# A change to a kernel

A Trainium2 kernel in raw Bass. Each change is traced through the code before it is run; then its result is given, and at the end why.

## The inputs

From the reference program:

~~~python
kernel_name = 'mk_decoder_preln_d2_seqx_r8_2ca469'
~~~

The reference program's inputs, by name, type and shape:

~~~text
x: float32 [8, 256, 256]
ctx_2048: float32 [8, 64, 256]
mask_BxSx4224_bf0: bool [8, 256, 528]
L0_attn_wq: float32 [256, 256]
L0_attn_bq: float32 [256]
L0_attn_wk: float32 [256, 256]
L0_attn_bk: float32 [256]
L0_attn_wv: float32 [256, 256]
L0_attn_bv: float32 [256]
L0_attn_wo: float32 [256, 256]
L0_attn_bo: float32 [256]
L0_xattn_wq: float32 [256, 256]
L0_xattn_wk: float32 [256, 256]
L0_xattn_wv: float32 [256, 256]
L0_xattn_wo: float32 [256, 256]
L0_ffn_router_weight: float32 [8, 256]
L0_ffn_w_in: float32 [8, 1024, 256]
L0_ffn_w_out: float32 [8, 256, 512]
L0_ffn_bias: float32 [256]
L1_attn_Wq: float32 [16, 256, 16]
L1_attn_bq: float32 [16, 16]
L1_attn_Wk: float32 [4, 256, 16]
L1_attn_bk: float32 [4, 16]
L1_attn_Wv: float32 [4, 256, 16]
L1_attn_bv: float32 [4, 16]
L1_xattn_Wq: float32 [256, 256]
L1_xattn_bq: float32 [256]
L1_xattn_Wkv: float32 [256, 512]
L1_xattn_bkv: float32 [512]
L1_xattn_Wp: float32 [256, 256]
L1_xattn_bp: float32 [256]
L1_ffn_w_router: float32 [256, 16]
L1_ffn_we1: float32 [16, 256, 128]
L1_ffn_we3: float32 [16, 256, 128]
L1_ffn_we2: float32 [16, 128, 256]
L1_ffn_ws1: float32 [256, 512]
L1_ffn_ws3: float32 [256, 512]
L1_ffn_ws2: float32 [512, 256]
~~~

## The kernel

This version passes the check below. Parts that the changes do not touch are left out, as marked.

~~~python
from contextlib import ExitStack
import numpy as np
import concourse.bass as bass
from concourse import mybir
F32 = mybir.dt.float32
BF = mybir.dt.bfloat16
I32 = mybir.dt.int32
ALU = mybir.AluOpType
ACT = mybir.ActivationFunctionType
AX = mybir.AxisListType.X
MAGIC = 12582912.0
BIG = 3.0e38
LN255 = float(np.log(255.0))
B, S, D, H, T = 8, 256, 256, 16, 16
class Signals:
# ... lines 16 to 20 left out
    def up(self, kind, *ix, by=1):
        if kind not in self.sem:
            self.sem[kind] = self.ctx.enter_context(self.nc.semaphore("s_" + kind))
        n = self.count.get(kind, 0) + by
        self.count[kind] = n
        if self.building:
            assert self.value[(kind, *ix)] == n, (kind, ix)
        else:
            assert (kind, *ix) not in self.value, (kind, ix)
            self.value[(kind, *ix)] = n
        return self.sem[kind], by
    def landing(self, kind, *ix):
        return self.up(kind, *ix, by=16)
    def at(self, kind, *ix):
        if any(type(i) is int and i < 0 for i in ix):
            return None
        if not self.building:
            return None
        return kind, self.value[(kind, *ix)]
class Queue:
    def __init__(self, e, sig, own):
        self.e, self.sig, self.seen, self.own, self.n = e, sig, {}, own, 0
    def wait_ge(self, *events):
        for ev in events:
            if ev is None:
                continue
            kind, v = ev
            if self.seen.get(kind, 0) < v:
                self.seen[kind] = v
                self.e.wait_ge(self.sig.sem[kind], v)
    def step(self):
        self.n += 1
        return self.sig.up(self.own, self.n)
    def chain(self):
        return self.sig.at(self.own, self.n) if self.n else None
class Tally:
# ... lines 57 to 60 left out
    iota = dma_start = indirect_dma_start = then_inc = wait_ge = same
    def value_load(self, *a, **k):
        return 0
class Banks:
    def __init__(self, sig):
        self.sig, self.of = sig, {}
# ... lines 67 to 73 left out
        before, self.until[b] = self.until[b], until
        self.of[key] = b
        return b, [self.sig.at(*k) for k in before]
def bc(ap, dim, n):
    shape = list(ap.shape)
    ix = tuple(slice(None) for _ in range(dim)) + (None,)
    return ap[ix].to_broadcast(shape[:dim] + [n] + shape[dim:])
def heads(ap, d):
    return ap.rearrange("p (h d) -> p h d", d=d)
def halves(ap):
    return ap.rearrange("p (k n) -> p k n", k=2)
class Work:
    def __init__(self, region, at, end):
        self.region, self.n, self.end = region, at, end
    def __call__(self, n, dt=F32):
        a = self.n
        self.n += n
        assert self.n <= self.end, (self.n, self.end)
        v = self.region[:, a:a + n]
        return v if dt is F32 else v.bitcast(dt)
def decoder(nc, I, out):
    with ExitStack() as ctx:
        sig = Signals(nc, ctx)
        up, landing, at = sig.up, sig.landing, sig.at
        banks = Banks(sig)
        def sb(name, shape, dt=F32):
            return ctx.enter_context(nc.sbuf_tensor(name, shape, dt))
# ... lines 101 to 104 left out
        xn = sb("xn", [128, 2, D])
        st = sb("st", [128, T, 6])
# ... lines 107 to 112 left out
        slotc = sb("slotc", [128, 1])
# ... lines 114 to 117 left out
        aux = sb("aux", [128, 1024])
        W = sb("W", [128, 24576])
        ctxT = sb("ctxT", [128, 2, 512])
# ... lines 121 to 137 stand in the diff
        win0, wout0 = halves(W[:, 0:16384]), W[:, 16384:24576]
        we13, we2 = halves(W[:, 0:8192]), W[:, 8192:12288]
        ws13, ws2 = halves(W[:, 12288:14336]), W[:, 14336:15360].rearrange("p (c n) -> p c n", c=4)
        w_r1 = halves(W[:, 15360:15392])
# ... lines 142 to 153 stand in the diff
        def rows_of(name):
            return I[name].rearrange("(k p) n -> p k n", p=128)
        def spread(name):
            v = I[name]
            return bass.AP(v.tensor, v.offset, [[0, 128]] + [list(p) for p in v.ap])
# ... lines 159 to 163 left out
        def x_ready(s, t):
            return [at("x" if t < 2 else "x1" if t < 8 else "x2", 0) if s == 0 else None,
                    at("x_a0", t) if s == 1 else None, at("x_c0", t) if s == 2 else None,
                    at("x_e", 0, t, 1) if s == 3 else None, at("x_a1", t) if s == 4 else None,
                    at("x_c1", t) if s == 5 else None]
        def xnT_read(s, p):
# ... lines 170 to 175 stand in the diff
            q.wait_ge(*x_ready(s, t))
            e.bn_stats(st[:, t, :], x[:, t, :]).then_inc(*q.step())
# ... lines 178 to 184 left out
        def ln_norm1(q, s, t, base=()):
# ... lines 186 to 197 left out
        def ln_norm(q, s, p, base=()):
# ... lines 199 to 217 left out
        def router_mms(q, L, p, ring):
            NE, w = (8, w_r0) if L == 0 else (16, w_r1)
# ... lines 220 to 224 left out
        def router_copy(q, L, p):
            NE = 8 if L == 0 else 16
# ... lines 227 to 229 left out
        def ends(s):
            if s == 0:
                return []
            if s == 1:
                return [at("x_a0", T - 1), at("f1t", 0, B - 1, 1), at("ps2", 0, B - 1, 3, 2), at("pv", 0, B - 1, 3),
                        at("consts", "all")]
            if s == 2:
                return [at("x_c0", T - 1), *ends(1)]
            if s == 3:
                return [at("down", 0, 38), at("u_t", 0, 38), at("up", 0, 38), at("x_t", 0, 38), at("x_b0", T - 1)] + y_stored(0)
# ... lines 240 to 249 stand in the diff
                    g.pop(0)
                n -= 1
        class Attention:
            def __init__(self, L):
# ... lines 254 to 258 left out
                if L == 0:
                    qk = [wb(2048) for _ in range(6)]
# ... lines 261 to 282 left out
                self.DQ = nc.dram_tensor(f"q_parts{L}", (2, 3, 128, 512), BF, kind="Internal").ap()
                self.DK = nc.dram_tensor(f"k_parts{L}", (2, 3, self.KR, 512 if L == 0 else 256), BF, kind="Internal").ap()
# ... lines 285 to 294 left out
            def beside(self, i, u, kv):
# ... lines 296 to 549 left out
            def scalar(self, q):
                L = self.L
                kv = [kv_scalar(q) if L == 1 else mix_scalar(q)]
# ... lines 553 to 581 left out
            def pool_fin2(self, q, b, j):
                t = 2 * b + j
                q.wait_ge(*x_ready(0, t), at("w_o0", "b"), at("xn", 0, t))
# ... lines 585 to 597 stand in the diff
                q.wait_ge(q.chain())
# ... lines 599 to 601 left out
                kv = [kv_pool(q)] if L == 1 else []
                for i in range(-2, B + 1):
                    if i >= 1:
                        for j in range(2):
# ... lines 606 to 614 stand in the diff
            def sp_rows(self, q):
# ... lines 616 to 621 left out
            def sp_stack(self, q, b):
# ... lines 623 to 629 left out
                def rows(D, c, n):
# ... lines 631 to 637 left out
            def sp_max(self, q, b):
                L, qs, NA = self.L, self.qs[b % 3], self.NA
                q.wait_ge(at("mT", L, b))
                for c in range(3):
                    q.e.dma_start(qs[NA + c:NA + c + 1, :, :], self.mT[16 * c:16 * c + 16, :]).then_inc(*landing("mrow", L, b, c))
            def sync(self, q, beside):
# ... lines 644 to 649 stand in the diff
                    if i + 1 < B:
                        if i + 1 >= 0:
                            self.sp_max(q, i + 1)
        def mix_tensor(q, ring):
# ... lines 654 to 689 left out
        class Cross0:
# ... lines 691 to 759 left out
            def vector(self, q):
                e, sm = q.e, self.sm
                q.wait_ge(*ends(1))
                for i in range(2):
# ... lines 764 to 769 stand in the diff
                        o, ps = 8 * j + 16 * (b % 2), PS[banks.of["c0s", b, j]][:, 0:320]
                        q.wait_ge(at("c0_s", b, j), *ends(1))
                        e.tensor_reduce(sm[:, o:o + 1], ps, AX, ALU.max).then_inc(*q.step())
# ... lines 773 to 800 left out
            def scalar(self, q):
                e, sm = q.e, self.sm
                self.act_front(q, 0)
                for b in range(B):
# ... lines 805 to 819 left out
                    if b:
# ... lines 821 to 826 stand in the diff
                        ln_pow(q, 2, b - 1)
                    if b + 2 < B:
                        ln_pow(q, 1, b + 2)
                    if b + 1 < B:
# ... lines 831 to 845 stand in the diff
                self.Sel, self.Ia, self.v8, self.w8, self.rep = te(wr), te(wr), te(wr, 8), te(wr, 8), te(wr, 8)
                self.selb = wr(T * NE // 2, BF).rearrange("p (t e) -> p t e", e=NE)
                self.cb = wr((T + 1) * NE // 2, BF).rearrange("p (t e) -> p t e", e=NE)
                self.base1 = wr(NE)
                self.idx = te(wr, K).bitcast(I32)
                self.G, self.Ib = te(wk), te(wk)
# ... lines 852 to 880 stand in the diff
                self.rsh, self.rso = (1, 2, 3, 4), (5, 6, 7)
                self.row_max = NE * RS
# ... lines 883 to 885 left out
            def pe_slots(self, q):
                L, NT, NC, HD = self.L, self.NT, self.NC, self.HD
# ... lines 888 to 930 left out
            def y_by(self, s):
                return "y_d" if self.L == 1 or s % 2 else "y_a"
            def pe_rank(self, q, p, ring):
                L, NE = self.L, self.NE
# ... lines 935 to 938 left out
                q.e.matmul(PS[b][:, 0:2 * NE], oneb[:, :], self.cb[:, 2 * p:2 * p + 2, :].rearrange("p t e -> p (t e)"),
# ... lines 940 to 946 stand in the diff
                router_mms(q, L, B - 1, self.rl)
                steps(shared, 2)
# ... lines 949 to 953 left out
                b, free = banks.take(self.rl, ("row", L), [("plan", L, "offs")])
                q.wait_ge(at("plan", L, "col"), *free)
# ... lines 956 to 962 stand in the diff
                    ba, fa = banks.take(self.rsh, ("sh_a", blk, c), [("sh_s", blk, c)])
                    q.wait_ge(at("xnT", 5, 2 * blk), at("xnT", 5, 2 * blk + 1), *self.w_in(), *fa)
                    pair_mms(q, PS[ba][:, :], [(ws13[:, k, 128 * c:128 * c + 128], xs[k]) for k in range(2)]).then_inc(*up("sh_a", blk, c))
                    yield
                    bb, fb = banks.take(self.rsh, ("sh_b", blk, c), [("sh_m", blk, c)])
                    q.wait_ge(*fb)
                    pair_mms(q, PS[bb][:, :], [(ws13[:, k, 512 + 128 * c:640 + 128 * c], xs[k]) for k in range(2)]).then_inc(*up("sh_b", blk, c))
                    yield
                for i in range(4):
                    bk, free = banks.take(self.rso, ("sh_o", 4 * blk + i), [("x_s", 4 * blk + i)])
                    q.wait_ge(at("sh_m", blk, 3), *free)
                    mm = pair_mms(q, PS[bk][:, 0:256], [(self.sU[c][:, 128 * i:128 * i + 128], ws2[:, c, :]) for c in range(4)])
                    mm.then_inc(*up("sh_o", 4 * blk + i))
                    yield
            def tensor(self, q):
# ... lines 978 to 985 stand in the diff
                for i in range(self.NE):
                    e.memset(self.base1[:, i:i + 1], float(RS * i + 1)).then_inc(*q.step())
                e.memset(self.cb[:, 0, :], 0.0).then_inc(*q.step())
                e.memset(self.rep, BIG).then_inc(*up("rep", L))
            def dve_rank_a(self, q, p):
                L, e, K, Sel, v8, rep, lg = self.L, q.e, self.K, self.Sel, self.v8, self.rep, Lg[self.L]
                ts = slice(2 * p, 2 * p + 2)
# ... lines 993 to 1011 left out
            def dve_rank_b(self, q, p):
                L, e, Ia, w8 = self.L, q.e, self.Ia, self.w8
                ts = slice(2 * p, 2 * p + 2)
# ... lines 1015 to 1022 left out
                for t in (2 * p, 2 * p + 1):
# ... lines 1024 to 1037 stand in the diff
                def do(inst):
                    inst.then_inc(*q.step())
# ... lines 1040 to 1046 stand in the diff
                steps([self.dve_rank_b(q, B - 1)], 99)
                ce, cf, endt = self.ce, self.cf, self.endt
                q.wait_ge(at("tot", L), *self.base())
# ... lines 1050 to 1056 left out
                cu, ot, s = endt, cf, 1
                while s < NE:
                    e.tensor_tensor(ot[:, s:NE], cu[:, s:NE], cu[:, 0:NE - s], ALU.add).then_inc(*q.step())
# ... lines 1060 to 1068 stand in the diff
                e.tensor_scalar(col[:, 0:1], col[:, 0:1], NE - 1.0, 1024.0 if L == 0 else 256.0, ALU.min, ALU.mult).then_inc(*q.step())
                do(e.tensor_scalar(ce, ce, -128.0, float(RS), ALU.mult, ALU.add))
                do(e.tensor_tensor(cv, cv, ce, ALU.mult))
                do(e.tensor_reduce(col[:, 1:2], cv, AX, ALU.add))
                e.scalar_tensor_tensor(out=col[:, 1:2], in0=slotc[:, :], scalar=128.0, in1=col[:, 1:2], op0=ALU.mult, op1=ALU.add).then_inc(
                    *up("plan", L, "col"))
                steps(shared)
# ... lines 1076 to 1094 stand in the diff
                G, Sel, Ia, Ib, v8, w8, lg = self.G, self.Sel, self.Ia, self.Ib, self.v8, self.w8, Lg[L]
                e.tensor_tensor(lg, lg, v8[:, :, 0:1].to_broadcast([128, T, NE]), ALU.subtract).then_inc(*up("lg_d", L))
# ... lines 1097 to 1111 left out
                for j in range(K):
# ... lines 1113 to 1116 left out
                    e.tensor_tensor(Ib, Ib, G, ALU.mult).then_inc(*q.step())
                    yield
# ... lines 1119 to 1161 stand in the diff
                    q.wait_ge(at("sh_s", blk, c), at("sh_b", blk, c), at("sh_o", 4 * blk - 1), *self.base())
                    q.e.tensor_tensor(self.sU[c], self.sS[c % 2], PS[banks.of["sh_b", blk, c]][:, :], ALU.mult).then_inc(*up("sh_m", blk, c))
# ... lines 1164 to 1176 stand in the diff
                                             in1=x[:, t, :], op0=ALU.mult, op1=ALU.add).then_inc(*up("x_e", L, t, j))
            def vector(self, q):
# ... lines 1179 to 1200 stand in the diff
                        q.e.activation(Lg[L], Lg[L], ACT.Exp).then_inc(*up("lg_e", L))
                    if i < NT:
# ... lines 1203 to 1205 left out
                    if 1 <= i <= NT:
                        s = i - 1
                        q.wait_ge(at("up", L, s), at("u_t", L, s - 2), *self.base())
                        q.e.activation(self.Ub[s % 2], PS[banks.of["up", L, s, 0]][:, 0:HD], ACT.Silu).then_inc(*up("silu", L, s))
# ... lines 1210 to 1217 stand in the diff
                    q.e.activation(self.sS[c % 2], PS[banks.of["sh_a", blk, c]][:, :], ACT.Silu).then_inc(*up("sh_s", blk, c))
                    yield
            def pool_scatter(self, q, p):
                L, K = self.L, self.K
                for t in (2 * p, 2 * p + 1):
                    for j in range(K):
                        q.wait_ge(at("idx", L, p), at("xn", self.ln, t))
                        q.e.indirect_dma_start(XS[L], bass.IndirectOffsetOnAxis(ap=self.idx[:, t, j:j + 1], axis=0),
                                               xall[L][:, t, :], None).then_inc(*landing("sc", L, t, j))
# ... lines 1227 to 1232 stand in the diff
                if L == 0:
                    q.wait_ge(*self.base())
                    q.e.memset(kM, 0.0).then_inc(*up("kM0"))
# ... lines 1236 to 1274 stand in the diff
        vT, vq = halves(kvw(1024)), halves(kvw(512, BF))
        def kv_base():
            return ends(3)
        def kv_tensor(q, ring):
# ... lines 1279 to 1310 left out
                e.tensor_tensor(kv_f, PS[banks.of["kv", c]][:, :], bkv, ALU.add).then_inc(*up("kv_f", c))
# ... lines 1312 to 1389 left out
        class Cross1:
# ... lines 1391 to 1512 left out
            def dve_on(self, q, t):
                q.wait_ge(at("c1_rs", t), at("c1_pv", 8 * t + 7), at("c1_ot", t - 1))
                q.e.tensor_tensor(heads(self.On, 16), heads(PS[7][:, 0:256], 16), bc(self.rs, 2, 16), ALU.mult).then_inc(*up("c1_On", t))
            def vector(self, q):
# ... lines 1517 to 1526 stand in the diff
                experts[1].dve_rank_init(q)
                queries, rank = [self.dve_queries(q, 0)], []
# ... lines 1529 to 1591 left out
            def pool_nb(self, q, t, h):
                q.wait_ge(at("c1_mx", t, h), at("c1_sq", t), at("c1_exp", t - 1, h))
                q.e.tensor_scalar(self.nb[:, h:h + 1], self.mm[:, h:h + 1], self.nsq[t % 2][:, h:h + 1], LN255, ALU.mult, ALU.add).then_inc(
# ... lines 1595 to 1603 stand in the diff
                        self.pool_nb(q, *self.unit(i - 1))
# ... lines 1605 to 1608 left out
                    if h == 11 and t < T:
                        q.wait_ge(at("x_a1", t), at("w_cr1", "bp"), at("xn", 4, t))
                        q.e.tensor_tensor(x[:, t, :], x[:, t, :], bp1, ALU.add).then_inc(*up("c1_xb", t))
                    if h in (12, 13) and self.ln4(t):
# ... lines 1613 to 1619 stand in the diff
        cross0, cross1 = Cross0(), Cross1()
        experts = [Experts(0), Experts(1)]
# ... lines 1622 to 1628 left out
        def vector_program(q):
# ... lines 1630 to 1633 left out
            e.tensor_copy(idb[:, :], W[:, 0:128]).then_inc(*q.step())
            e.tensor_copy(maskQ[:, :], W[:, 128:256]).then_inc(*q.step())
# ... lines 1636 to 1642 stand in the diff
            cross0.vector(q)
            experts[0].vector(q)
# ... lines 1645 to 1662 left out
        def sync_program(q):
            e = q.e
            xd, od = I["x"].rearrange("(t p) d -> p t d", p=128), out.rearrange("(t p) d -> p t d", p=128)
            def late(dst, src, *name):
                return lambda: e.dma_start(dst, src).then_inc(*landing(*name))
# ... lines 1668 to 1677 left out
            attention[0].sync(q, [
                [late(x[:, 8:16, :], xd[:, 8:16, :], "x2", 0)],
                [late(w_o0, rows_of("w_o0"), "w_o0", "w"), late(b_o0, spread("b_o0"), "w_o0", "b"),
# ... lines 1681 to 1720 stand in the diff
        for name, program in programs.items():
# ... lines 1722 to 1731 left out
def constants():
# ... lines 1733 to 1740 left out
        for _ in range(3):
# ... lines 1742 to 1749 left out
    rows = np.ones((15, H, S), np.float32)
# ... lines 1751 to 1793 left out
    I = {k: nc.dram_tensor(f"in_{k}", v.shape, mybir.dt.from_np(v.dtype), kind="ExternalInput").ap()
         for k, v in arrays.items()}
# ... lines 1796 to 1799 left out
~~~

## The check

Each version is built for the chip and then run in the instruction-level simulator with its race detector on. The run must end, and the outputs must be finite and agree with the reference within bounds. A version can fail by a data race, a semaphore race, a deadlock, NaN or inf, wrong values, a read of memory that it has not written, or a refusal by the build. The simulator fills memory that was never written with NaN and refuses most reads of bytes that still belong to an earlier tile.

## Change 1, to the kernel above

~~~diff
--- before.py
+++ after.py
@@ -121,17 +121,15 @@
         ctxNw = sb("ctxN", [128, 8 * D])
         ctxV, ctxQ = ctxNw[:, 0:1024].rearrange("p (c d) -> p c d", c=4), halves(ctxNw[:, 1024:2048])
         work = sb("work", [128, 9700])
-        SM = sb("SM", [128, 5392])
+        SM = sb("SM", [128, 5396])
         RS = 2048 + 128
-        XW = D + 8
-        XS = [nc.dram_tensor("xs_scratch0", (8 * RS + 128, D), F32, kind="Internal").ap(),
-              nc.dram_tensor("xs_scratch1", (16 * RS + 128, XW), F32, kind="Internal").ap()]
-        YS = [nc.dram_tensor("ys_scratch0", (39 * 128, D), F32, kind="Internal").ap(),
-              nc.dram_tensor("ys_scratch1", (512 + 4 * S * B, D), F32, kind="Internal").ap()]
+        XW, NYS = (D + 4, D + 8), (3, 6)
+        XS = [nc.dram_tensor(f"xs_scratch{L}", ((8, 16)[L] * RS + 128, XW[L]), F32, kind="Internal").ap() for L in range(2)]
+        YS = [nc.dram_tensor(f"ys_scratch{L}", (128 * NYS[L] + (2, 4)[L] * S * B, D), F32, kind="Internal").ap() for L in range(2)]
         small = Work(SM, 0, 5136)
-        w_att = [halves(small(1536)), halves(W[:, 18464:19232])]
-        b_qk = [small(4), W[:, 19232:19235]]
-        b_v = [small(256), W[:, 19235:19299]]
+        w_att = [halves(small(1536)), halves(work[:, 6700:7468])]
+        b_qk = [small(4), work[:, 7468:7471]]
+        b_v = [small(256), work[:, 7471:7535]]
         w_o0, b_o0 = halves(small(512)), small(256)
         w_xa, w_r0, b_m0 = halves(small(2048)), halves(small(16)), small(256)
         w_kq, w_vo = w_xa[:, :, 256:512], w_xa[:, :, 512:768]
@@ -142,12 +140,14 @@
         o = 15392
         wq1, wkv, wp1 = halves(W[:, o:o + 512]), halves(W[:, o + 512:o + 1536]), halves(W[:, o + 1536:o + 2048])
         bq1, bkv, bp1 = W[:, o + 2048:o + 2304], W[:, o + 2304:o + 2816], W[:, o + 2816:o + 3072]
-        zt256, sloti = SM[:, 5136:5392], work[:, 9364:9365].bitcast(I32)
-        xall = [work[:, 5604:9700].rearrange("p (t n) -> p t n", t=T), W[:, 19616:19616 + T * XW].rearrange("p (t n) -> p t n", t=T)]
-        zt1 = W[:, 19616 + T * XW:19616 + (T + 1) * XW]
-        yt = [W[:, 19616 + 4 * D * i:19616 + 4 * D * i + 4 * D] for i in range(4)]
+        sloti = work[:, 9364:9365].bitcast(I32)
+        xall = [work[:, 5540:5540 + T * XW[0]].rearrange("p (t n) -> p t n", t=T),
+                W[:, 19616:19616 + T * XW[1]].rearrange("p (t n) -> p t n", t=T)]
+        zt = [SM[:, 5136:5396], W[:, 19616 + T * XW[1]:19616 + (T + 1) * XW[1]]]
+        yt = [[SM[:, 4096:4608], SM[:, 4608:5120], ctxNw[:, 0:512], ctxNw[:, 512:1024]],
+              [W[:, 19616 + 4 * D * i:19616 + 4 * D * i + 4 * D] for i in range(4)]]
         ext_i, seq_i, seq = aux[:, 0:64].bitcast(I32), aux[:, 64:144].bitcast(I32), aux[:, 144:224]
-        Lg = [work[:, 5476:5604].rearrange("p (t n) -> p t n", t=T), ctxNw[:, 1608:1864].rearrange("p (t n) -> p t n", t=T)]
+        Lg = [aux[:, 312:440].rearrange("p (t n) -> p t n", t=T), ctxNw[:, 1608:1864].rearrange("p (t n) -> p t n", t=T)]
         kM = SM[:, 0:4096].bitcast(BF).rearrange("p (h n) -> p h n", h=H)
         Vq = ctxNw[:, 1024:1536].bitcast(BF).rearrange("p (c n) -> p c n", c=4)
         sv = ctxNw[:, 1536:1540]
@@ -170,6 +170,16 @@
             return [None, at("vv", 0, p), at("c0_s", p, 1), at("lg", 0, p), at("vv", 1, p), at("c1_q", 2 * p + 1)][s]
         def normed(s, t):
             return xall[0 if s == 2 else 1][:, t, 0:D] if s in (2, 5) else xn[:, t % 2, :]
+        def pool_numbers(q, L):
+            K = (2, 4)[L]
+            q.wait_ge(*ends(1 if L == 0 else 4))
+            q.e.iota(ext_i[:, 0:T * K], pattern=[[128 * K, T], [1, K]], base=128 * NYS[L], channel_multiplier=K).then_inc(*q.step())
+            q.e.iota(seq_i, pattern=[[1, 80]], base=0, channel_multiplier=0).then_inc(*up("iota", L))
+        def dve_numbers(q, L):
+            K = (2, 4)[L]
+            q.wait_ge(at("iota", L), *ends(1 if L == 0 else 4))
+            q.e.tensor_copy(seq, seq_i).then_inc(*q.step())
+            q.e.tensor_copy(xall[L][:, :, D + K:D + 2 * K], ext_i[:, 0:T * K].rearrange("p (t j) -> p t j", j=K)).then_inc(*up("numbers", L))
         ln_before = {}
         def ln_stat(q, s, t):
             e = q.e
@@ -240,10 +250,9 @@
             if s == 4:
                 return [at("x_a1", T - 1), at("f1t", 1, B - 1, 1), at("ps2", 1, B - 1, 3, 2), at("pv", 1, B - 1, 3)]
             return [at("x_c1", T - 1), at("c1_s", T - 1, H - 1), at("c1_ot", T - 1), at("c1_o", T - 1)]
-        stored = ("st", "su")
         def y_stored(L):
-            NT, NY = ((39, 2), (79, 4))[L]
-            return [at(f"{stored[L]}{i}", (NT - 1 - i) // NY * NY + i) for i in range(NY)]
+            NT, NY = (39, 79)[L], NYS[L]
+            return [at(f"st{i}", L, (NT - 1 - i) // NY * NY + i) for i in range(NY)]
         def steps(g, n=1):
             while n and g:
                 if next(g[0], "end") == "end":
@@ -585,13 +594,7 @@
                 q.e.tensor_tensor(x[:, t, :], x[:, t, :], b_o0, ALU.add).then_inc(*up("xa0", t))
             def gpsimd(self, q):
                 L, e = self.L, q.e
-                if L == 1:
-                    for t in range(2):
-                        experts[0].fetch(q, t)
                 ln_pow(q, self.ln, 0)
-                if L == 1:
-                    experts[0].fetch(q, 2)
-                    experts[0].fetch(q, 3)
                 q.wait_ge(*self.base())
                 for i in range(2):
                     e.memset(self.V4[i], 0.0).then_inc(*q.step())
@@ -606,9 +609,6 @@
                             (self.pool_fin1 if L == 1 else self.pool_fin2)(q, i - 1, j)
                     if self.next_ln(i):
                         s, p = self.next_ln(i)
-                        if s == 3 and p + 1 < B:
-                            experts[0].fetch(q, 2 * p + 2)
-                            experts[0].fetch(q, 2 * p + 3)
                         ln_pow(q, s, p)
                     for u in range(12):
                         self.beside(i, u, kv)
@@ -644,6 +644,9 @@
                 for i in range(-2, B):
                     if i + 2 < B:
                         self.sp_stack(q, i + 2)
+                    if self.L == 1 and i + 4 < B:
+                        experts[0].results(q, 2 * i + 8)
+                        experts[0].results(q, 2 * i + 9)
                     if beside:
                         for load in beside.pop(0):
                             load()
@@ -764,6 +767,7 @@
                     for j in range(2):
                         e.memset(self.Pm[i][j], 0.0).then_inc(*(up("c0_z") if (i, j) == (1, 1) else q.step()))
                 experts[0].dve_rank_init(q)
+                dve_numbers(q, 0)
                 self.dve_front(q, 0)
                 for b in range(B):
                     for j in range(2):
@@ -821,6 +825,7 @@
                         ln_copy(q, 2, b - 1)
                 router_copy(q, 0, B - 2)
             def gpsimd(self, q):
+                pool_numbers(q, 0)
                 self.pool_front(q, 0)
                 for b in range(B):
                     if b:
@@ -831,15 +836,15 @@
                         self.pool_front(q, b + 1)
                     if b > 1:
                         steps([experts[0].pool_scatter(q, b - 2)], 99)
-                steps([experts[0].pool_scatter(q, B - 2)], 99)
+                experts[0].rows_out = [experts[0].pool_scatter(q, B - 2)]
         class Experts:
             def __init__(self, L):
                 self.L, self.rows_out = L, []
                 self.NE, self.K, self.NT, self.NC = (8, 2, 39, 4) if L == 0 else (16, 4, 79, 1)
                 NE, K, NT = self.NE, self.K, self.NT
                 self.HD = HD = 128 * self.NC
-                self.NX, self.NY = (3, 2) if L == 0 else (4, 4)
-                wr = Work(work, *((4640, 5476) if L == 0 else (8460, 9700)))
+                self.NX, self.NY = (3, 4)[L], NYS[L]
+                wr = Work(work, *((4640, 5540) if L == 0 else (8460, 9700)))
                 wk = Work(work, 0, 4640 if L == 0 else 8460)
                 def te(w, n=NE, dt=F32):
                     return w(T * n, dt).rearrange("p (t e) -> p t e", e=n)
@@ -852,29 +857,25 @@
                 self.s1 = wk(2 * T).rearrange("p (a t) -> p a t", a=2)
                 if L == 0:
                     self.gk = ctxNw[:, 1544:1576].rearrange("p (t e) -> p t e", e=K)
-                    self.idy = ctxNw[:, 1576:1608].rearrange("p (t e) -> p t e", e=K).bitcast(I32)
                 else:
                     self.gk = te(wk, K)
-                self.ce, self.cf, self.endt, self.shift = [wk(NE) for _ in range(4)]
-                self.col, self.offrow = wk(2), wk(256)[0:1, :].bitcast(I32)
+                self.ce, self.cf, self.endt = [wk(NE) for _ in range(3)]
+                self.col, self.offrow = wk(2), aux[0:1, 512:768].bitcast(I32)
                 self.tails = wk(NE)[0:1, :].bitcast(I32)
                 self.offs, self.rows = self.offrow[:, 0:128], self.offrow[:, 128:256]
-                self.XB = [wk(256 if L == 0 else XW) for _ in range(self.NX)]
+                self.XB = [wk(XW[L]) for _ in range(self.NX)]
                 self.XT = [halves(wk(256)) for _ in range(2)]
                 self.cmp = wk(NE)
-                if L == 0:
-                    self.YG = [SM[:, 4096 + 256 * i:4352 + 256 * i] for i in range(4)] + [ctxNw[:, 256 * i:256 * i + 256] for i in range(4)]
-                else:
-                    self.YG = [yt[i // 4][:, 256 * (i % 4):256 * (i % 4) + 256] for i in range(16)]
+                self.YG = [v[:, 256 * j:256 * j + 256] for v in yt[L] for j in range(K)]
                 self.Ub = [wk(HD) for _ in range(2)]
                 self.UT = [wk(HD) for _ in range(2)]
                 self.YB = [wk(256) for _ in range(self.NY)]
                 if L == 1:
                     self.sU = [wk(512) for _ in range(4)]
                     self.sS = [wk(512) for _ in range(2)]
-                    self.El, self.own = aux[:, 224:232].rearrange("p (t e) -> p t e", t=2), aux[:, 232:312]
-                    self.cmpt = wk(NT * NE).rearrange("p (t e) -> p t e", e=NE)
-                    self.dm, self.dst = [wk(5) for _ in range(self.NY)], [wk(1).bitcast(I32) for _ in range(self.NY)]
+                self.El, self.own = aux[:, 224:224 + 2 * K].rearrange("p (t e) -> p t e", t=2), aux[:, 232:312]
+                self.cmpt = ctxNw[:, 0:NT * NE].rearrange("p (t e) -> p t e", e=NE)
+                self.dm, self.dst = [wk(K + 1) for _ in range(self.NY)], [wk(1).bitcast(I32) for _ in range(self.NY)]
                 self.rl = (0, 1)
                 self.rh = (1, 2, 3, 4) if L == 0 else (1, 2, 3)
                 self.ra, self.rt, self.ro = (0,), (5,), (6, 7)
@@ -940,7 +941,7 @@
                            start=False, stop=True, skip_group_check=True).then_inc(*up("rank", L, p))
             def pe_route(self, q):
                 L, NE = self.L, self.NE
-                shared = [self.pe_shared(q, 0)] if L == 1 else []
+                shared = self.shared = [self.pe_shared(q, 0), self.pe_shared(q, 1)] if L == 1 else []
                 steps(shared, 4)
                 ln_turn(q, self.ln, B - 1, self.rl)
                 steps(shared)
@@ -956,7 +957,7 @@
                 for i in range(2):
                     mm = q.e.transpose(PS[b][0:1, 128 * i:128 * i + 128], self.col[:, i:i + 1], idf[:, :])
                 mm.then_inc(*up("row", L))
-                steps(shared, 99)
+                steps(shared, 9)
             def pe_shared(self, q, blk):
                 xs = [xnT[:, k, 512 * blk:512 * blk + 512] for k in range(2)]
                 for c in range(4):
@@ -978,8 +979,7 @@
                 self.pe_route(q)
                 self.pe_slots(q)
                 if self.L == 1:
-                    for blk in range(1, 4):
-                        steps([self.pe_shared(q, blk)], 99)
+                    steps(self.shared + [self.pe_shared(q, 2), self.pe_shared(q, 3)], 99)
             def dve_rank_init(self, q):
                 L, e = self.L, q.e
                 q.wait_ge(*ends(1 if L == 0 else 4))
@@ -1024,14 +1024,11 @@
                     e.max(w8[:, t, :], Ia[:, t, :]).then_inc(*q.step())
                 yield
                 q.wait_ge(q.chain())
-                if L == 0:
-                    e.tensor_scalar(self.idx[:, ts, :], w8[:, ts, 0:self.K], -1.0, None, ALU.add).then_inc(*up("idx", L, p))
-                    return
                 e.tensor_scalar(self.idx[:, ts, :], w8[:, ts, 0:self.K], -1.0, None, ALU.add).then_inc(*q.step())
                 e.tensor_scalar(self.El, w8[:, ts, 0:self.K], 1.0 / RS, -0.5 - 0.5 / RS, ALU.mult, ALU.add).then_inc(*q.step())
                 yield
-                q.wait_ge(q.chain(), at("c1_z", 1))
-                e.tensor_scalar(xall[1][:, ts, D:D + 4], self.El, MAGIC, MAGIC, ALU.add, ALU.subtract).then_inc(*up("idx", L, p))
+                q.wait_ge(q.chain(), at("numbers", L))
+                e.tensor_scalar(xall[L][:, ts, D:D + self.K], self.El, MAGIC, MAGIC, ALU.add, ALU.subtract).then_inc(*up("idx", L, p))
             def dve_route(self, q):
                 L, e, NE, K, NT = self.L, q.e, self.NE, self.K, self.NT
                 G, Sel, Ia, Ib, v8, w8, lg = self.G, self.Sel, self.Ia, self.Ib, self.v8, self.w8, Lg[L]
@@ -1040,7 +1037,7 @@
                     q.wait_ge(q.chain())
                 ln_stats(q, self.ln, B - 1)
                 ln_norm(q, self.ln, B - 1, self.base())
-                shared = [self.dve_shared(q, 0)] if L == 1 else []
+                shared = [self.dve_shared(q, 0), self.dve_shared(q, 1)] if L == 1 else []
                 steps(shared)
                 steps([self.dve_rank_a(q, B - 1)], 99)
                 steps(shared)
@@ -1060,9 +1057,6 @@
                     do(e.tensor_copy(ot[:, 0:s], cu[:, 0:s]))
                     cu, ot = ot, cu
                     s *= 2
-                do(e.tensor_tensor(self.shift, cu, ce, ALU.subtract))
-                do(e.tensor_scalar(self.shift, self.shift, 128.0, 1.0, ALU.mult, ALU.add))
-                e.tensor_tensor(self.shift, self.shift, self.base1, ALU.subtract).then_inc(*q.step())
                 cv, col = self.cmp, self.col
                 do(e.tensor_scalar(cv, cu, slotc[:, :], None, ALU.is_le))
                 do(e.tensor_reduce(col[:, 0:1], cv, AX, ALU.add))
@@ -1076,19 +1070,22 @@
                 q.wait_ge(at("row", L))
                 e.tensor_scalar(self.offrow, PS[banks.of["row", L]][0:1, 0:256], float(NE * RS), None, ALU.min).then_inc(*up("plan", L, "offs"))
                 steps(shared)
-                if L == 1:
-                    do(e.tensor_tensor(self.cmpt, bc(cu, 1, NT), bc(seq[:, 0:NT], 2, NE), ALU.is_le))
-                    e.tensor_reduce(self.own[:, 0:NT], self.cmpt, AX, ALU.add).then_inc(*q.step())
-                    for i in range(self.NY):
-                        e.tensor_scalar(self.dm[i][:, 4:5], slotc[:, :], 128.0 * i, None, ALU.add).then_inc(*q.step())
-                steps(shared, 99)
+                do(e.tensor_tensor(self.cmpt, bc(cu, 1, NT), bc(seq[:, 0:NT], 2, NE), ALU.is_le))
+                e.tensor_reduce(self.own[:, 0:NT], self.cmpt, AX, ALU.add).then_inc(*q.step())
+                for i in range(self.NY):
+                    e.tensor_scalar(self.dm[i][:, K:K + 1], slotc[:, :], 128.0 * i, None, ALU.add).then_inc(*q.step())
+                steps(shared, 7)
+                self.later = shared
             def dve_place(self, q, s):
+                L, K, i = self.L, self.K, s % self.NY
+                xb, dm = self.XB[s % self.NX], self.dm[i]
+                q.wait_ge(at(f"ld{s % self.NX}", L, s), at("place", L, s - self.NY, 1), q.chain())
+                q.e.scalar_tensor_tensor(out=dm[:, 0:K], in0=xb[:, D:D + K], scalar=self.own[:, s:s + 1], in1=xb[:, D + K:D + 2 * K],
+                                         op0=ALU.is_equal, op1=ALU.mult).then_inc(*up("place", L, s, 0))
+            def dve_dst(self, q, s):
                 L, i = self.L, s % self.NY
-                xb, dm = self.XB[s % self.NX], self.dm[i]
-                q.wait_ge(at(f"ld{s % self.NX}", L, s), q.chain())
-                q.e.scalar_tensor_tensor(out=dm[:, 0:4], in0=xb[:, D:D + 4], scalar=self.own[:, s:s + 1], in1=xb[:, D + 4:D + 8],
-                                         op0=ALU.is_equal, op1=ALU.mult).then_inc(*up("place", L, s, 0))
-                q.wait_ge(at("place", L, s, 0), at(f"su{i}", s - self.NY))
+                dm = self.dm[i]
+                q.wait_ge(at("place", L, s, 0), at(f"st{i}", L, s - self.NY))
                 q.e.tensor_reduce(self.dst[i], dm, AX, ALU.max).then_inc(*up("place", L, s, 1))
             def dve_gates(self, q):
                 L, e, NE, K = self.L, q.e, self.NE, self.K
@@ -1119,43 +1116,28 @@
                     q.wait_ge(q.chain())
                     e.tensor_reduce(self.gk[:, :, j], Ib, AX, ALU.add).then_inc(*q.step())
                     yield
-                if L == 1:
-                    return
-                q.wait_ge(q.chain())
-                e.tensor_tensor(Ib, Ia, bc(self.shift, 1, T), ALU.add).then_inc(*q.step())
-                yield
-                q.wait_ge(q.chain())
-                e.tensor_tensor(Ib, Ib, Sel, ALU.mult).then_inc(*q.step())
-                yield
-                q.wait_ge(q.chain())
-                for t in range(T):
-                    e.max(w8[:, t, :], Ib[:, t, :]).then_inc(*q.step())
-                    if t % 4 == 3:
-                        yield
-                q.wait_ge(q.chain())
-                e.tensor_scalar(self.idy, w8[:, :, 0:K], -1.0, None, ALU.add).then_inc(*up("idy", L))
             def dve_slots(self, q):
                 L, NT, HD = self.L, self.NT, self.HD
                 gates = [self.dve_gates(q)]
                 for i in range(1, NT + 3):
-                    if L == 1 and i <= NT:
-                        self.dve_place(q, i - 1)
                     steps(gates)
                     if i <= NT:
                         s = i - 1
                         src = PS[banks.of["up", L, s, 1]][:, 0:HD] if L == 0 else PS[banks.of["up", L, s, 0]][:, HD:2 * HD]
                         q.wait_ge(at("silu", L, s))
                         q.e.tensor_tensor(self.Ub[s % 2], self.Ub[s % 2], src, ALU.mult).then_inc(*up("u", L, s))
+                        self.dve_place(q, s)
                     if 2 <= i <= NT + 1:
                         s = i - 2
                         q.wait_ge(at("u_t", L, s), at("down", L, s - 2), *self.base())
                         q.e.tensor_copy(self.UT[s % 2], PS[banks.of["u_t", L, s]][:, 0:HD]).then_inc(*up("uT", L, s))
                     if i >= 3:
+                        self.dve_dst(q, i - 3)
                         self.y_copy(q, i - 3, "y_d", q.e.tensor_copy)
             def y_copy(self, q, s, by, copy):
                 L, i = self.L, s % self.NY
                 if self.y_by(s) == by:
-                    q.wait_ge(at("down", L, s), at(f"{stored[L]}{i}", s - self.NY), *self.base())
+                    q.wait_ge(at("down", L, s), at(f"st{i}", L, s - self.NY), *self.base())
                     copy(self.YB[i], PS[banks.of["down", L, s]][:, 0:256]).then_inc(*up(by, L, s))
             def dve_shared(self, q, blk):
                 for c in range(4):
@@ -1164,13 +1146,13 @@
                     yield
                 for i in range(4):
                     t = 4 * blk + i
-                    q.wait_ge(at("sh_o", t), at("xn", 5, t))
+                    q.wait_ge(at("sh_o", t), at("xn", 5, t), at("x_e", 1, t, 3) if t >= 12 else None)
                     q.e.scalar_tensor_tensor(out=x[:, t, :], in0=PS[banks.of["sh_o", t]][:, 0:256], scalar=0.2, in1=x[:, t, :],
                                              op0=ALU.mult, op1=ALU.add).then_inc(*up("x_s", t))
                     yield
             def add(self, q, t):
                 L, K = self.L, self.K
-                q.wait_ge(at(f"g{t % 4}", L, t, K - 1) if L == 0 else at(f"ld{t % 4}", 2, t), at("x_b0", t) if L == 0 else at("x_s", t))
+                q.wait_ge(at(f"ld{t % 4}", 2 + L, t), at("x_b0", t) if L == 0 else at("x_s", t) if t < 12 else at("xn", 5, t))
                 for j in range(K):
                     q.wait_ge(q.chain(), at("x_e", L, t, j - 1))
                     q.e.scalar_tensor_tensor(out=x[:, t, :], in0=self.YG[(K * t + j) % len(self.YG)], scalar=self.gk[:, t, j:j + 1],
@@ -1179,22 +1161,21 @@
                 self.dve_route(q)
                 self.dve_slots(q)
                 if self.L == 1:
-                    for blk in range(1, 4):
-                        beside = [self.dve_shared(q, blk)]
-                        steps(beside, 4)
-                        for t in range(4 * blk - 4, 4 * blk):
-                            self.add(q, t)
-                            steps(beside, 1)
-                    for t in range(12, 16):
+                    beside = self.later + [self.dve_shared(q, 2), self.dve_shared(q, 3)]
+                    for t, n in enumerate((1, 1, 2, 2, 2, 1, 1, 1, 1, 2, 2, 1, 1, 1, 2, 1)):
+                        steps(beside, n)
                         self.add(q, t)
+                    steps(beside, 99)
             def scalar(self, q):
                 L, NT, HD = self.L, self.NT, self.HD
-                shared = [self.act_shared(q, 0)] if L == 1 else []
+                shared = [self.act_shared(q, 0), self.act_shared(q, 1)] if L == 1 else []
                 steps(shared, 2)
                 ln_copy(q, self.ln, B - 1)
                 steps(shared)
                 router_copy(q, L, B - 1)
-                steps(shared, 99)
+                steps(shared)
+                self.zeros(q, "zu", 1)
+                steps(shared, 3)
                 for i in range(NT + 3):
                     if i == 2:
                         q.wait_ge(at("lg_d", L))
@@ -1210,8 +1191,7 @@
                     if i >= 3:
                         self.y_copy(q, i - 3, "y_a", q.e.copy)
                 if L == 1:
-                    for blk in range(1, 4):
-                        steps([self.act_shared(q, blk)], 99)
+                    steps(shared + [self.act_shared(q, 2), self.act_shared(q, 3)], 99)
             def act_shared(self, q, blk):
                 for c in range(4):
                     q.wait_ge(at("sh_a", blk, c), at("sh_m", blk, c - 2) if c > 1 else at("sh_m", blk - 1, c + 2), *self.base())
@@ -1227,6 +1207,7 @@
                         yield
             def gpsimd(self, q):
                 L, K = self.L, self.K
+                steps(self.rows_out, self.K - 1)
                 ln_pow(q, self.ln, B - 1)
                 steps(self.rows_out, 99)
                 steps([self.pool_scatter(q, B - 1)], 99)
@@ -1236,39 +1217,35 @@
                     for t in range(T):
                         q.wait_ge(at("x_c0", t), at("w_xa", "r"), at("xn", 2, t))
                         q.e.tensor_tensor(x[:, t, :], x[:, t, :], b_m0, ALU.add).then_inc(*up("x_b0", t))
-                else:
-                    for n in range(self.NT):
-                        q.wait_ge(at("y_d", L, n), at("place", L, n, 1))
-                        q.e.indirect_dma_start(YS[1], bass.IndirectOffsetOnAxis(ap=self.dst[n % self.NY], axis=0),
-                                               self.YB[n % self.NY], None).then_inc(*landing(f"su{n % self.NY}", n))
-            def fetch(self, q, t):
-                L, K = self.L, self.K
-                q.wait_ge(*y_stored(L), at("sc", L, T - 1, K - 1), at("idy", L), at("x_b0", T - 1))
-                q.wait_ge(at("x_e", L, t - 4, K - 1))
-                for j in range(K):
-                    q.e.indirect_dma_start(self.YG[(K * t + j) % len(self.YG)], None, YS[0],
-                                           bass.IndirectOffsetOnAxis(ap=self.idy[:, t, j:j + 1], axis=0)).then_inc(*landing(f"g{t % 4}", L, t, j))
+                for n in range(self.NT):
+                    q.wait_ge(at(self.y_by(n), L, n), at("place", L, n, 1))
+                    q.e.indirect_dma_start(YS[L], bass.IndirectOffsetOnAxis(ap=self.dst[n % self.NY], axis=0),
+                                           self.YB[n % self.NY], None).then_inc(*landing(f"st{n % self.NY}", L, n))
+            def zeros(self, q, kind, first):
+                L = self.L
+                q.wait_ge(at("plan", L, "tails"), at(kind, 0, 6 + first) if L else at("dummy", 0))
+                for i in range(first, self.NE, 2):
+                    row = q.e.value_load(self.tails[0:1, i:i + 1], min_val=0, max_val=self.NE * RS - 128)
+                    q.e.dma_start(XS[L][bass.ds(row, 128), :], zt[L]).then_inc(*landing(kind, L, i))
             def sync(self, q):
                 L, NT, NX, NY = self.L, self.NT, self.NX, self.NY
                 def load(s):
-                    q.wait_ge(at("sc", L, T - 1, self.K - 1), at("zt", L, self.NE - 1), at("plan", L, "offs"))
+                    q.wait_ge(at("sc", L, T - 1, self.K - 1), at("zt", L, self.NE - 2), at("zu", L, self.NE - 1), at("plan", L, "offs"))
                     row = q.e.value_load(self.rows[0:1, s:s + 1], min_val=0, max_val=self.row_max)
-                    q.wait_ge(at("x_t", L, s - NX), at("place", L, s - NX, 0) if L else None, *self.base())
+                    q.wait_ge(at("x_t", L, s - NX), at("place", L, s - NX, 0), *self.base())
                     q.e.dma_start(self.XB[s % NX], XS[L][bass.ds(row, 128), :]).then_inc(*landing(f"ld{s % NX}", L, s))
-                q.wait_ge(at("plan", L, "tails"), at("zt", 0, 7) if L else at("dummy", 0))
-                zeros = zt1 if L else zt256
-                for i in range(self.NE):
-                    row = q.e.value_load(self.tails[0:1, i:i + 1], min_val=0, max_val=self.NE * RS - 128)
-                    q.e.dma_start(XS[L][bass.ds(row, 128), :], zeros).then_inc(*landing("zt", L, i))
-                for i in range(NX - 1):
+                self.zeros(q, "zt", 0)
+                for i in range(NT):
                     load(i)
-                for i in range(NT + 3):
-                    if i + NX - 1 < NT:
-                        load(i + NX - 1)
-                    if i >= 3 and L == 0:
-                        s = i - 3
-                        q.wait_ge(at(self.y_by(s), L, s))
-                        q.e.dma_start(YS[0][128 * s:128 * s + 128, :], self.YB[s % NY]).then_inc(*landing(f"st{s % NY}", s))
+                    if i == 6 and L == 0:
+                        q.e.dma_start(w_att[1], rows_of("w_att1")).then_inc(*landing("w_at1", "w"))
+                        q.e.dma_start(b_qk[1], I["b_qk1"]).then_inc(*landing("w_at1", "qk"))
+                        q.e.dma_start(b_v[1], spread("b_v1")).then_inc(*landing("w_at1", "b"))
+            def results(self, q, t):
+                L, K = self.L, self.K
+                q.wait_ge(*y_stored(L), at("dummy", L), at("x_e", L, t - 4, K - 1))
+                rows = YS[L][128 * NYS[L] + 128 * K * t:128 * NYS[L] + 128 * K * (t + 1), :]
+                q.e.dma_start(yt[L][t % 4], rows.rearrange("(p j) d -> p (j d)", j=K)).then_inc(*landing(f"ld{t % 4}", 2 + L, t))
         kvw = Work(W, 0, 12288)
         kv_f, kv_am, kv_s, kv_r = kvw(512), kvw(16), kvw(16), kvw(16)
         K3 = kvw(512, BF).rearrange("p (h c) -> p h c", c=64)
@@ -1517,10 +1494,8 @@
                 e = q.e
                 q.wait_ge(*ends(4))
                 e.memset(self.Q3, 0.0).then_inc(*up("c1_z"))
-                e.memset(zt1, 0.0).then_inc(*q.step())
-                q.wait_ge(at("iota", 1))
-                e.tensor_copy(seq, seq_i).then_inc(*q.step())
-                e.tensor_copy(xall[1][:, :, D + 4:D + 8], ext_i.rearrange("p (t j) -> p t j", j=4)).then_inc(*up("c1_z", 1))
+                e.memset(zt[1], 0.0).then_inc(*q.step())
+                dve_numbers(q, 1)
                 q.wait_ge(at("kv_Vq"), at("w_cr1", "bp"))
                 for k in range(2):
                     e.tensor_scalar(wp1[:, k, :], wp1[:, k, :], sv[:, k:k + 1], None, ALU.mult).then_inc(*up("c1_wp", k))
@@ -1595,9 +1570,7 @@
                     *up("c1_nb", t, h))
             def gpsimd(self, q):
                 rows_out = []
-                q.wait_ge(*ends(4))
-                q.e.iota(ext_i, pattern=[[512, T], [1, 4]], base=512, channel_multiplier=4).then_inc(*q.step())
-                q.e.iota(seq_i, pattern=[[1, 80]], base=0, channel_multiplier=0).then_inc(*up("iota", 1))
+                pool_numbers(q, 1)
                 self.pool_Q3(q, 0)
                 for i, (t, h) in enumerate(self.rounds):
                     if 1 <= i < self.N + 1:
@@ -1613,7 +1586,7 @@
                         ln_pow1(q, 4, 2 * self.ln4(t) + h - 12)
                     if h == 13 and self.ln5(t - 1) is not None:
                         rows_out.append(experts[1].pool_scatter(q, self.ln5(t - 1)))
-                    if h % 2 == 0:
+                    if h % 2 == 0 and t < T:
                         steps(rows_out)
                 experts[1].rows_out = rows_out
         attention = [Attention(0), Attention(1)]
@@ -1636,7 +1609,7 @@
             e.tensor_copy(maskK[:, :], W[:, 256:384]).then_inc(*q.step())
             e.tensor_copy(upb[:, :], W[:, 384:512]).then_inc(*q.step())
             e.memset(oneb[:, :], 1.0).then_inc(*q.step())
-            e.memset(zt256, 0.0).then_inc(*up("consts", "z256"))
+            e.memset(zt[0], 0.0).then_inc(*up("consts", "z"))
             q.wait_ge(at("iota"))
             e.tensor_copy(slotc[:, :], sloti).then_inc(*up("consts", "all"))
             attention[0].vector(q)
@@ -1681,40 +1654,34 @@
                  late(w_xa, rows_of("w_xa0"), "w_xa", "w")],
                 [late(ctxT[:, :, :], rows_of("ctxT"), "w_xa", "T"), late(b_m0, spread("b_m0"), "w_xa", "m"),
                  late(w_r0, rows_of("w_r0"), "w_xa", "r")] +
-                [late(XS[0][8 * RS:8 * RS + 128, :], zt256, "dummy", 0)],
+                [late(XS[0][8 * RS:8 * RS + 128, :], zt[0], "dummy", 0)],
                 *[[w] for w in win]])
             q.wait_ge(*ends(1))
             e.dma_start(win0[:, 1, 4096:8192], win_d[:, 1, 4096:8192]).then_inc(*landing("w_m0", "c"))
             e.dma_start(wout0.rearrange("p (c n) -> p c n", c=32), I["w_out0"].rearrange("(c p) n -> p c n", p=128)).then_inc(*landing("w_m0", "d"))
             experts[0].sync(q)
+            for t in range(4):
+                experts[0].results(q, t)
             q.wait_ge(at("down", 0, 38))
-            e.dma_start(w_att[1], rows_of("w_att1")).then_inc(*landing("w_at1", "w"))
-            e.dma_start(b_qk[1], I["b_qk1"]).then_inc(*landing("w_at1", "qk"))
-            e.dma_start(b_v[1], spread("b_v1")).then_inc(*landing("w_at1", "b"))
             attention[1].sp_rows(q)
-            e.dma_start(wq1, rows_of("w_q1")).then_inc(*landing("w_cr1", "q"))
-            e.dma_start(wkv, rows_of("w_kv1")).then_inc(*landing("w_cr1", "kv"))
-            e.dma_start(wp1, rows_of("w_p1")).then_inc(*landing("w_cr1", "p"))
-            e.dma_start(bq1, spread("b_q1")).then_inc(*landing("w_cr1", "bq"))
-            e.dma_start(bkv, spread("b_kv1")).then_inc(*landing("w_cr1", "bkv"))
-            e.dma_start(bp1, spread("b_p1")).then_inc(*landing("w_cr1", "bp"))
-            attention[1].sync(q, [[], [],
+            attention[1].sync(q, [
+                [late(wq1, rows_of("w_q1"), "w_cr1", "q"), late(wkv, rows_of("w_kv1"), "w_cr1", "kv"), late(wp1, rows_of("w_p1"), "w_cr1", "p"),
+                 late(bq1, spread("b_q1"), "w_cr1", "bq"), late(bkv, spread("b_kv1"), "w_cr1", "bkv"), late(bp1, spread("b_p1"), "w_cr1", "bp")],
+                [],
                 [late(ws13, rows_of("ws13"), "w_m1", "s")],
                 [late(ws2, I["ws2"].rearrange("(c p) n -> p c n", p=128), "w_m1", "t")],
                 [late(w_r1, rows_of("w_r1"), "w_m1r", "r")],
                 [late(we2.rearrange("p (c n) -> p c n", c=16), I["we2"].rearrange("(c p) n -> p c n", p=128), "w_m1", "2")]])
             q.wait_ge(*ends(4), at("kv_Vq"), at("kv_q"), at("kv_kM", 3, 1))
             e.dma_start(we13, rows_of("we13")).then_inc(*landing("w_m1", "1"))
-            q.wait_ge(at("c1_z", 1))
-            e.dma_start(XS[1][16 * RS:16 * RS + 128, :], zt1).then_inc(*landing("dummy", 1))
+            q.wait_ge(at("numbers", 1))
+            e.dma_start(XS[1][16 * RS:16 * RS + 128, :], zt[1]).then_inc(*landing("dummy", 1))
             experts[1].sync(q)
-            q.wait_ge(*y_stored(1), at("dummy", 1))
             for t in range(T + 4):
-                q.wait_ge(at("x_e", 1, t - 4, 3))
                 if t < T:
-                    rows = YS[1][512 + 512 * t:1024 + 512 * t, :].rearrange("(p j) d -> p (j d)", j=4)
-                    e.dma_start(yt[t % 4], rows).then_inc(*landing(f"ld{t % 4}", 2, t))
+                    experts[1].results(q, t)
                 if t >= 4:
+                    q.wait_ge(at("x_s", t - 4), at("x_e", 1, t - 4, 3))
                     e.dma_start(od[:, t - 4, :], x[:, t - 4, :]).then_inc(*landing("out", t - 4))
             q.wait_ge(at("out", T - 1))
         programs = {"pe": tensor_program, "dve": vector_program, "act": scalar_program, "pool": gpsimd_program, "sp": sync_program}
~~~

### Trace

1. Hunks in order.
- SM grows to 5396. XS and YS are now sized with the per-layer XW=(260,264) and NYS=(3,6). `w_att[1]`, `b_qk[1]`, `b_v[1]` move to work[6700:7535].
- `xall[0]` becomes work[5540:9700], `zt[0]` SM[5136:5396], `yt[0]` SM[4096:5120] plus ctxNw[0:1024], `Lg[0]` aux[312:440].
- `pool_numbers` and `dve_numbers` are new (kinds "iota", "numbers"). `y_stored` uses `st{i}`.
- The pool `fetch` calls go; SP `results` calls come.
- Experts: NY, wr, XB, El, own, cmpt, dm, dst and offrow change. Shared blocks are re-staged on PE, DVE and ACT. Zero DMAs split into "zt" (SP) and "zu" (ACT). Layer 0 stores become indirect on Pool.
- `dve_dst` splits from `dve_place`. The add/x_s order changes for t>=12. The weight loads in the sync program move.

2. Space. Layer 0 wr: 5·128+64+68+8+32 = 812, so 4640+812 = 5452 <= 5540. Layer 0 wk: 256+32+24+2+8+780+512+8+1024+1024+768+9+3 = 4450 <= 4640. Layer 1 wk: 512+32+64+48+2+16+1056+512+16+256+256+1536+2048+1024+30+6 = 7414 <= 8460. 5540+16·260 = 9700 exactly. SM gains 16 bytes per partition. All fit.

3. Layer 0 placement numbers. The iota gives 384+256t+2p+j. YS[0] has 384+4096 rows and the largest id is 4479, in bounds. The trash column is `slotc + 128*i` for i=0..2, at most 383, below every real id, so MAX picks the real one. Zero rows give 0 and fall to trash. Each indirect store has unique destinations, which the Trainium skill's DMA page requires. Experts: w8/2176−0.5−0.5/2176 equals e+(pos+0.5)/2176−0.5, and MAGIC rounds it to e. Unused tiles read dummy rows, own is 8, so trash. `results` reads 256 rows from 384+256t as (p j), which matches YG index (2t+j)%8.

4. Is the routing data there before the scatter? D+K:D+2K is written under "numbers", D:D+K under "idx" after `at("numbers", L)`, and `pool_scatter` waits idx and xn. The zero tile is 260 wide, like an XS[0] row. Closed.

5. Slot loop, layer 0, NY=3. At i=1: place(0). At i=3: place(2), dst(0). At i=4: place(3) waits place(0,1), done at i=3, and dst(1). At i=41: dst(38). dst(s) waits `st{i}` of s−3, whose pool DMA needs y(s−3) and place(s−3,1), both issued earlier. `load(s)` waits x_t(s−3) and place(s−3,0). `y_stored(0)` gives 36, 37, 38; for layer 1, i=0 gives 78 and i=1 gives 73. No cycle and no two stores in flight on one st semaphore.

6. Zeros. SP does even and ACT odd experts; `load` waits (zt, NE−2) and (zu, NE−1), the last of each. Layer 1 waits (zt,0,6) or (zu,0,7). Each semaphore has one issuing engine. Scattered rows lie below the tails, so the two writers are disjoint.

7. Shared staging, layer 1. `steps` spends one count on an ended generator.
- ACT: 2+1+1 gives c0..c3 of block 0, then zeros, then 3: end, (1,0), (1,1).
- DVE visible: 1+1+1+1+7 = 11: four c, four x_s, end, (1,0), (1,1). It matches ACT.
- PE visible: 4+1+2+9 = 16, which ends at sh_a(1,1), while DVE (1,1) needs sh_b(1,1), the 17th. Is this a deadlock? Five lines between `steps(shared, 2)` and the row bank are left out, and a single `steps(shared)` there makes 17. The deciding line is left out, so nothing can be concluded from it. The other two engines agreeing at exactly (1,1) fits 17.
- ACT waits plan tails after supplying all of block 0, and the visible DVE steps before it need only c0 and c1.

8. The tail. Remaining DVE steps are block 1: 7, block 2: 9, block 3: 9. The tuple gives x_s 4,5 at t=2; 6,7 at t=3; 8 at t=8; 9,10 at t=9; 11 at t=10; 12 at t=14; 13 at t=15. Every add(t<12) has its x_s first. x_s 12 waits x_e(12), issued at t=12; x_s 13 waits x_e(13); 14 and 15 come last. The output waits both events. Closed.

9. `w_att[1]` lands at i==6 inside old `xall[0]`. load(0) has already waited for the last "sc", whose full count means all scatters landed. The PE transposes of those rows precede idx, hence the scatters. Attention 1's own buffers in work are left out.

10. SP order in attention 1: results 0..3 come first. i=−2 does sp_stack(0), then results 4,5 waiting x_e 0,1; i=3 does 14,15. sp_stack of a block already needs the adds of that block, and block i+4 waits only on block i+2. No cycle appears. The loads of wq1 through bp1 still follow `at("down", 0, 38)`. The ld kinds rise in SP order, and their counts stay separate through the x_e waits.

11. `results` overwrites SM. b_m0 sits at 4628:4884 (1536+4+256+512+256+2048+16 = 4628), inside `yt[0][1]` = SM[4608:5120]. Its readers are the pool x_b0 adds. The old `fetch` waited `at("x_b0", T - 1)`; `results` waits y_stored, dummy and x_e. What orders the adds before the write? The adds precede all 39 indirect stores in the Pool program, and y_stored waits for the last stores. The Trainium skill's GPSIMD page warns that consecutive Pool instructions are no barrier between cores, so this rests on program order through a DMA, without an explicit wait. In time the adds lie 39 stores earlier. This is a possible race, not a certain one.

12. ctxNw. cmpt in layer 0 is 0:312 and its use ends before place and therefore before `results`. In layer 1, 79·16 = 1264 overlaps Vq at 1024:1536. DVE waits `self.base()` first, and the x_c1 event depends on the Vq products. Lg[1] at 1608 is clear. Other users of aux during cross 0 are left out. `pool_numbers` waits ends(1), as `Cross0.vector` does, so no new cycle shows.

13. Weighing. Index arithmetic, slot reuse, semaphores and the tail order close. Two doubts remain: b_m0 against `results(1)`, held by Pool program order plus the st waits, and the PE step count in left-out lines. The riskiest access is the SP write of SM[4608:5120], closed by `q.wait_ge(*y_stored(L), ...)` if Pool order counts. The forecast is a pass, with a data race as the main alternative.

Verdict before the run: it passes the check (chance of passing: 66 in 100).

### Result

The version failed with a data race.

~~~text
RaceCondition: Single-core race (core 0)
WRITE(SM) without proper synchronization with prior op READ(SM) which is Pool instruction #135, but this WRITE is only synchronized with Pool instructions through #111. The current op is SDMA packets on HWDGE queue of SP (qSPDynamicHW) engines 0,1,2,3,4,5,6,7,8,9,10,11,12,13,14,15 (#219 on engine 0).
Prior Instruction I-21847 :  PL TensorTensor out=[dt.float32@x_set+3840:[[4096, 128], [1, 256]]] in=[dt.float32@x_set+3840:[[4096, 128], [1, 256]], dt.float32@SM_set+4628:[[5396, 128], [1, 256]]] op=AluOpType.add  update:S[s_x_b0]++1
Current Instruction I-24688 :  SP DMACopy out=[dt.float32@SM_set+4608:[[5396, 128], [1, 512]]] in=[dt.float32@ys_scratch0_set+163840:[[512, 128], [1, 512]]] queue=qSPDynamicHW mode=Copy oob_is_err=True cce_op=AluOpType.bypass single_packet=False ant_dge_precooked=True  update:S[s_ld1]+=16
~~~

## Trying a fix

Step 11 found this: `results` (I-24688) writes `yt[0][1]`, SM[4608:5120], over `b_m0` at 4628, read by Pool add I-21847, #135. The write is synchronized only through Pool #111. `results` needs the old `fetch` wait on `at("x_b0", T - 1)`, which covers every add.

~~~diff
--- before.py
+++ after.py
@@ -1244,5 +1244,5 @@
             def results(self, q, t):
                 L, K = self.L, self.K
-                q.wait_ge(*y_stored(L), at("dummy", L), at("x_e", L, t - 4, K - 1))
+                q.wait_ge(*y_stored(L), at("dummy", L), at("x_b0", T - 1), at("x_e", L, t - 4, K - 1))
                 rows = YS[L][128 * NYS[L] + 128 * K * t:128 * NYS[L] + 128 * K * (t + 1), :]
                 q.e.dma_start(yt[L][t % 4], rows.rearrange("(p j) d -> p (j d)", j=K)).then_inc(*landing(f"ld{t % 4}", 2 + L, t))
~~~

The final count of `x_b0` covers all sixteen adds, so SP cannot overwrite `b_m0` before they end. Pool issues the adds before its stores, and they need nothing from `results`, so no cycle arises; in layer 1 the count is already seen. No space changes. The main risk is a hidden fault in layer 1: the PE step count of step 7, or buffers in left-out lines that share `work` or `aux`. Chance of passing: 70 in 100.

The patched version passed the check.

The run confirms that the added `x_b0` wait removes the reported race and that no other fault shows in the check; the patched version was not run on a chip. The patch cures the fault and leaves the change whole. It gives up little: `results(q, 0)` also waits for the adds, although its tile SM[4096:4608] ends below `b_m0`. In layer 1 `seen` leaves out the wait. The printed code shows no further place to mend.

## Why change 1 failed

A store's completion count vouches for the store's data and for what the store waited for, not for Pool compute that was merely issued before it. The message applies that rule: the stores that `y_stored(0)` waits for follow the adds in Pool's program, yet the read still counts as unordered. Before the change the overwriting load was a Pool `fetch` that waited for the last `x_b0`.

For a chip, the pages cited here give no guarantee of the order either. The Trainium skill's GPSIMD page says a core starts the next instruction while others still work, and its DMA page puts the generation of Pool DMA descriptors on cores 0 and 1. The adds are issued ahead of all 39 stores, so actual harm seems unlikely but is unclear; not run.

The trace in hindsight. Step 11 had the exact pair and the wait that the old `fetch` carried. It then called the pair a possible race, and step 13 treated it as held "if Pool order counts". That assumed the completion of a Pool-issued DMA carries the completion of earlier Pool compute.

The printed code spoke against this. Each store waits only `at(self.y_by(n), L, n), at("place", L, n, 1)`, neither of which is an `x_b0` event, and step 11 had itself cited the page's warning about Pool order. "In time the adds lie 39 stores earlier" is elapsed time, not an order. With t−4 negative for t=1, nothing else in `results` could supply the missing event.

The second doubt, the PE count in step 7, concerns lines that the patched version keeps unchanged, and that version passed.

To carry over. When a buffer's overwriting load moves from one queue to another, list each wait the old load carried and find at the new one that wait or another that orders the same accesses. The completion of a DMA issued from Pool does not stand for completion of Pool compute issued before it, unless a wait or an explicit drain orders the DMA after that compute.
